# A change to a kernel

A Trainium2 kernel in raw Bass. Each change is traced through the code before it is run; then its result is given, and at the end why.

## The inputs

From the reference program:

~~~python
kernel_name = 'mk_decoder_preln_d1_seqx_r8_6d1da4'
~~~

The reference program's inputs, by name, type and shape:

~~~text
x: float32 [4, 512, 128]
ctx_1024: float32 [4, 77, 128]
mask_BxS2_ik0: int32 [4, 77]
L0_attn_Wq: float32 [128, 128]
L0_attn_bq: float32 [128]
L0_attn_Wk: float32 [128, 128]
L0_attn_bk: float32 [128]
L0_attn_Wv: float32 [128, 128]
L0_attn_bv: float32 [128]
L0_attn_Wo: float32 [128, 128]
L0_attn_bo: float32 [128]
L0_xattn_Wq: float32 [128, 128]
L0_xattn_bq: float32 [128]
L0_xattn_Wk: float32 [128, 128]
L0_xattn_bk: float32 [128]
L0_xattn_Wv: float32 [128, 128]
L0_xattn_bv: float32 [128]
L0_ffn_gate_weight: float32 [8, 128]
L0_ffn_w_gate: float32 [8, 64, 128]
L0_ffn_w_up: float32 [8, 64, 128]
L0_ffn_w_down: float32 [8, 128, 64]
L0_ffn_ws_gate: float32 [128, 128]
L0_ffn_ws_up: float32 [128, 128]
L0_ffn_ws_down: float32 [128, 128]
~~~

## The kernel

This version passes the check below. Parts that the changes do not touch are left out, as marked.

~~~python
import struct
from contextlib import ExitStack
import concourse.bass as bass
from concourse import mybir
ALU = mybir.AluOpType
ACT = mybir.ActivationFunctionType
AX_X = mybir.AxisListType.X
F32 = mybir.dt.float32
BF16 = mybir.dt.bfloat16
I32 = mybir.dt.int32
U32 = mybir.dt.uint32
P = 128
B = 4
N = 512
NT = N // P
H = 16
DK = P // H
NK = 77
E = 8
FC = 5
NPART = 3
QK = NPART * NPART * DK
ROWX = 96
KM = 96
KS = ROWX + NPART
KMX = ROWX + NPART
# ... lines 27 to 31 left out
START = 1
FAR = -1e30
MAX_TILES = [(qt, g, k) for qt, k in enumerate((4, 2, 1, 1)) for g in range(0, 4, k)]
NM = len(MAX_TILES)
XMAX_TILES = [(qt, h, n) for qt in range(NT) for h, n in ((0, 6), (6, 5), (11, 5))]
PIECES = ([[(g, 0, 0)] for g in range(4)]
          + [[(g, 1, 0), (g, 3, 384)] for g in range(4)]
          + [[(0, 2, 0), (1, 2, 256)], [(2, 2, 0), (3, 2, 256)]])
# ... lines 40 to 48 stand in the diff
def heads(half, e):
    return slice(8 * half + e, 8 * half + 8, 2)
def head(half, e, g):
    return 8 * half + 2 * g + e
def on_pool(t):
    return t % TPG in POOL_TILES
def set_tiles(s):
    return range(TPG * (s // 3) + SETS[s % 3][0], TPG * (s // 3) + SETS[s % 3][1])
# ... lines 57 to 60 left out
def first(b):
    return isinstance(b, int) and b == 0
BANK_USES = (4 + 4 * (NM + 1)) // 2
def front_uses(b):
    return 0 if first(b) else BANK_USES * b - 6
def max_uses(b, grp, last=False):
    if grp == 0:
        return BANK_USES * b + 2
    return BANK_USES * b + 8 + 6 * (grp - 1) + (2 if grp == 3 and not last else 0)
# ... lines 70 to 89 stand in the diff
            slot(i, s=b, c=None if first(b) else b - 1, last=last)
        for i in range(HEAD):
            slot(i, s=None if last else b + 1, c=b, e=None if first(b) else b - 1)
    for i in range(HEAD):
# ... lines 94 to 103 left out
def decoder_layer(nc, x, ctx_in, mask, wq, wk, wv, wo, wxq, wxk, wxv, bias_cols, bias_rows,
# ... lines 105 to 108 left out
    with ctx:
# ... lines 110 to 131 left out
        id_f = sb("id_f", [P, P])
        id_b = sb("id_b", [P, P], BF16)
        diag_f = sb("diag_f", [P, P])
        diag_b = sb("diag_b", [P, P], BF16)
        dec = sb("dec", [P, 3, N])
        sel_f = sb("sel_f", [P, 4, P])
        sel_b = sb("sel_b", [P, 4, P], BF16)
# ... lines 139 to 151 left out
        xn = sb("xn", [P, NT, P])
# ... lines 153 to 157 left out
        Qs = sb("Qs", [P, H, N], BF16)
        Ks = sb("Ks", [P, H, N], BF16)
        Vs = sb("Vs", [P, NT, H, 32])
        v_sb = sb("v_sb", [P, NT, P])
        mx = sb("mx", [P, NT, 4])
# ... lines 163 to 168 left out
        at = sb("at", [P, NT, P])
# ... lines 170 to 176 left out
        Kx = sb("Kx", [P, H, P], BF16)
        Vx = sb("Vx", [P, H, 32])
        statsx = sb("statsx", [P, NT, 6])
        mvx = sb("mvx", [P, NT, 2])
        vex = sb("vex", [P, NT])
        rstdx = sb("rstdx", [P, NT])
# ... lines 183 to 187 left out
        Qx = sb("Qx", [P, H, N], BF16)
# ... lines 189 to 193 left out
        Nx = sb("Nx", [P, 2, N])
        denx = sb("denx", [P, NT * 4, 2])
        atx = sb("atx", [P, NT, P])
        x2 = sb("x2", [P, NT, P])
# ... lines 198 to 207 left out
        comb_part = sb("comb_part", [P, NT, P // E, E], BF16)
        combT = sb("combT", [P, N], BF16)
        xe = sb("xe", [P, NT, P])
# ... lines 211 to 215 left out
        bank = [ctx.enter_context(nc.psum_tensor(f"bank{i}", [P, N], F32)) for i in range(8)]
        sc_bank = bank[0:2]
        mx_bank = bank[2:4]
        s_bank = bank[4]
        c_bank = bank[5:7]
        x_bank = bank[7]
# ... lines 222 to 229 left out
        s_ln = sem("s_ln")
# ... lines 231 to 233 left out
        s_tr = sem("s_tr")
# ... lines 235 to 237 left out
        stack_in = [sem("stack_in0"), sem("stack_in1")]
        max_ready = sem("max_ready")
        mb_free = [sem("mb_free0"), sem("mb_free1")]
        mx_split = sem("mx_split")
# ... lines 242 to 250 left out
        mask_rows = sem("mask_rows")
        ctx_in_s = sem("ctx_in_s")
        x_ln = sem("x_ln")
        x_rstd = sem("x_rstd")
        c_ready = sem("c_ready")
# ... lines 256 to 259 left out
        xk_in = sem("xk_in")
        xq_in = sem("xq_in")
# ... lines 262 to 264 left out
        xb_ready = sem("xb_ready")
        xb_free = sem("xb_free")
        x_norm = sem("x_norm")
        g_sig = sem("g_sig")
        g_step = sem("g_step")
        tanh_done = sem("tanh_done")
        gate_done = sem("gate_done")
# ... lines 272 to 282 left out
        def _(sp):
# ... lines 284 to 315 left out
            def stacks_in(b, half):
# ... lines 317 to 358 left out
            def x_max_rows(b):
                sp.wait_ge(xb_free, START + 8 * b + 1)
# ... lines 361 to 370 left out
            sp.wait_ge(mask_out, 16)
            def slot(i, s=None, c=None, e=None, last=False):
                if s is not None:
# ... lines 374 to 386 stand in the diff
                        stacks_in(s, 1)
                if c is not None:
                    if i == 1:
                        x_keys(c)
                    elif i == 3:
# ... lines 392 to 397 stand in the diff
            parts_out(0)
            stacks_in(0, 0)
            stacks_in(0, 1)
            s_max_rows(0, 0, False)
            batches(sp, slot)
            sp.wait_ge(y_out, START + 16 * B)
# ... lines 404 to 469 left out
        def _(act):
            act.wait_ge(w_in, 16 * N_W)
            def copy(dst, src, signal):
                act.activation(dst, src, ACT.Copy).then_inc(signal, 1)
            def s_front(b):
# ... lines 475 to 480 stand in the diff
                    act.wait_ge(s_split, START + 6 * b)
                    ps = mx_bank[1 - i]
                    act.activation(qk_f[:, i, :], ps[:, :], ACT.Identity, bias=bcol[:, i:i + 1])
                    act.activation(part[:, 0, :], ps[:, :], ACT.Identity, bias=bcol[:, i:i + 1])\
                       .then_inc(mb_free[1 - i], 1)
            def s_max_row(b, grp):
                act.wait_ge(mx_tr, START + 4 * b + grp + 1)
                act.wait_ge(max_row, START + 128 * b + 32 * grp)
                copy(mxT[:, :], mx_bank[1][0:NPART * 4, 0:N // 2].bitcast(BF16), mb_free[1])
            def s_exp(b, i, t):
                act.wait_ge(sc_ready, START + TILES * b + t + 1)
                act.wait_ge(pv_done, START + (max(i - 2, 0) if first(b) else SLOTS * b + i - 2))
                act.activation(Ps[:, t % TPG, :], sc_bank[t % 2][:, :], ACT.Exp, scale=SCALE)\
                   .then_inc(exp_done, 1)
            def s_out(b, half):
                act.wait_ge(pv_done, START + SLOTS * b + 6 * half + 6)
                if not first(b):
                    act.wait_ge(c_ready, START + c_written(b - 1, XMAX))
                copy(Nh[:, half, :], s_bank[:, :], sb_free)
# ... lines 500 to 516 stand in the diff
                   .then_inc(c_free[XQ % 2], 1)
            def c_max_row(b):
                act.wait_ge(xb_ready, START + 10 * b + 1)
                act.wait_ge(xmax_row, START + 32 * b)
                copy(mxxT[:, :], x_bank[0:NPART * H, 0:N // 2].bitcast(BF16), xb_free)
            def c_exp(b, t):
                u = XSCORE + t
                act.wait_ge(c_ready, START + c_written(b, u))
                act.wait_ge(xpv_done, START + 4 * b + max(t // 4 - 1, 0))
                act.activation(Px[:, t % 8, :], c_bank[u % 2][:, :], ACT.Exp, scale=SCALE)\
                   .then_inc(c_free[u % 2], 1)
            def c_out(b, half):
                act.wait_ge(xpv_done, START + 4 * b + 2 * half + 2)
                copy(Nx[:, half, :], x_bank[:, :], xb_free)
# ... lines 531 to 581 stand in the diff
        def _(dve):
            for stack in (Ks, Qx, Kx):
# ... lines 584 to 615 left out
            def norm_apply(src, m, r, dst, steps, at, scale_sem, scale_at):
# ... lines 617 to 622 left out
            def s_stats(b):
                dve.wait_ge(x_in, START + 16 * b + 16)
                norm_stats(xin, stats, mv, s_ln, 3 * b)
            def s_apply(b):
                dve.wait_ge(s_tr, START + b)
                norm_apply(xin, mv, rstd, xn, s_ln, 3 * b, s_rstd, 2 * b + 2)
            def s_front(b):
                n = front_uses(b)
                dve.wait_ge(scr_out, START + 48 * b)
                for i, part in ((0, q_part), (1, k_part)):
                    dve.wait_ge(mb_free[1 - i], START + n + 1 + i)
                    dve.tensor_tensor(qk_r[:, i, :], qk_f[:, i, :], part[:, 0, :], ALU.subtract)\
                       .then_inc(s_split, 1)
                for i, part in ((0, q_part), (1, k_part)):
                    dve.wait_ge(s_split, START + 6 * b + 1 + i)
                    dve.tensor_copy(part[:, 1, :], qk_r[:, i, :]).then_inc(s_split, 1)
                for i, part in ((0, q_part), (1, k_part)):
                    dve.wait_ge(s_split, START + 6 * b + 3 + i)
                    dve.tensor_tensor(part[:, 2, :], qk_r[:, i, :], part[:, 1, :], ALU.subtract)\
                       .then_inc(s_split, 1)
                dve.wait_ge(s_proj, START + 3 * b + 3)
# ... lines 644 to 661 stand in the diff
                    split(mx, mx_r, mx_part, mx_split, 16 * b + 4 * grp)
            def split(src, rest, part, steps, at):
                dve.tensor_copy(part[:, :, 0, :], src[:, :, :]).then_inc(steps, 1)
                dve.wait_ge(steps, START + at + 1)
                dve.tensor_tensor(rest[:, :, :], src[:, :, :], part[:, :, 0, :], ALU.subtract).then_inc(steps, 1)
                dve.wait_ge(steps, START + at + 2)
                dve.tensor_copy(part[:, :, 1, :], rest[:, :, :]).then_inc(steps, 1)
                dve.wait_ge(steps, START + at + 3)
                dve.tensor_tensor(part[:, :, 2, :], rest[:, :, :], part[:, :, 1, :], ALU.subtract)\
                   .then_inc(steps, 1)
            def s_decay(b, t):
                if not on_pool(t):
                    dve.wait_ge(exp_done, START + TILES * b + t + 1)
                    dve.tensor_tensor(Ps[:, t % TPG, :], Ps[:, t % TPG, :], dec[:, kind_of(t), :],
                                      ALU.mult).then_inc(dec_dve, 1)
            def normalise(b, half, ps, d, dst, ready, ready_at, steps, steps_at, free):
# ... lines 678 to 689 left out
            def s_tail(b, half):
                u = HALF[half]
                if half:
                    dve.wait_ge(c_free[HALF[0] % 2], START + c_uses(b, HALF[0]) + 1)
                normalise(b, half, c_bank[u % 2], den, at, c_ready, c_written(b, u), s_norm, 2 * b + half,
                          c_free[u % 2])
            def s_result(b):
                dve.wait_ge(c_ready, START + c_written(b, OUT_PROJ))
                dve.wait_ge(xb_done, START + b + 1)
                dve.wait_ge(x_norm, START + 3 * b)
                dve.tensor_tensor(x1[:, :, :], c_bank[OUT_PROJ % 2][:, :].rearrange("p (t d) -> p t d", d=P),
                                  xb[:, :, :], ALU.add).then_inc(c_free[OUT_PROJ % 2], 1)
            def c_keys(b):
# ... lines 703 to 715 left out
            def c_stats(b):
                dve.wait_ge(c_free[OUT_PROJ % 2], START + c_uses(b, OUT_PROJ) + 1)
                norm_stats(x1, statsx, mvx, x_ln, 6 * b)
            def c_apply(b):
                norm_apply(x1, mvx, rstdx, xn2, x_ln, 6 * b, x_rstd, 4 * b + 2)
            def c_front(b):
# ... lines 722 to 728 left out
            def c_max(b, n):
                qt, h, k = XMAX_TILES[n]
                u = XMAX + n
                dve.wait_ge(c_ready, START + c_written(b, u))
                dve.tensor_reduce(mxx[:, qt, h:h + k],
                                  c_bank[u % 2][:, 0:k * NK].rearrange("p (h k) -> p h k", k=NK),
                                  axis=AX_X, op=ALU.max, negate=True).then_inc(c_free[u % 2], 1)
            def c_max_split(b):
# ... lines 737 to 748 stand in the diff
                dve.wait_ge(x_norm, START + 3 * b + 3)
                norm_stats(x2, statsx, mvx, x_ln, 6 * b + 3)
            def routing(b):
                at = 12 * b
                dve.wait_ge(xb_free, START + 8 * b + 7)
                dve.tensor_scalar(sg[:, :, :], eg[:, :, :], 1.0, None, ALU.add).then_inc(g_step, 1)
                dve.wait_ge(g_step, START + at + 1)
                dve.reciprocal(eg[:, :, :], sg[:, :, :]).then_inc(g_step, 1)
                dve.wait_ge(g_step, START + at + 2)
# ... lines 758 to 760 left out
                last.then_inc(g_step, 1)
                dve.wait_ge(g_step, START + at + 3)
# ... lines 763 to 778 left out
                last.then_inc(g_step, 1)
                dve.wait_ge(g_step, START + at + 7)
                dve.tensor_tensor(comb_f[:, :, :], comb[:, 0], comb[:, 1], ALU.add).then_inc(g_step, 1)
                dve.wait_ge(g_step, START + at + 8)
                split(comb_f, comb_r, comb_part, g_step, at + 8)
            def expert(b, c):
                dve.wait_ge(tanh_done, START + FC * b + c + 1)
                dve.scalar_tensor_tensor(ga[:, :], th[:, :], 1.0, c_bank[0][:, :],
                                         ALU.add, ALU.mult).then_inc(c_free[0], 1)
                dve.wait_ge(c_ready, START + e_written(b, c, 1))
# ... lines 789 to 794 stand in the diff
                    dve.tensor_tensor(hm[:, c, :], hm[:, c, :], x_bank[:, :], ALU.mult)\
                       .then_inc(gate_done, 1)
            def result(b):
                dve.wait_ge(down_done, START + b + 1)
                dve.wait_ge(y_out, START + 16 * b)
# ... lines 800 to 862 stand in the diff
                mm(mx_bank[0][:, :], w_sb[:, WK, :], xnT[:, :]).then_inc(s_proj, 1)
                pe.wait_ge(mb_free[1], START + n + 1)
# ... lines 865 to 886 stand in the diff
                for t in range(NT):
                    ins = pe.transpose(mx_bank[1][:, P // 2 * t:P // 2 * (t + 1)].bitcast(BF16),
                                       mx_part[:, t].rearrange("p i h -> p (i h)"), id_b[:, :])
                ins.then_inc(mx_tr, 1)
            def s_scores(b, t):
                half, e = GROUPS[t // TPG]
# ... lines 893 to 904 left out
            def s_values(b, s):
                half, e = GROUPS[s // 3]
# ... lines 907 to 919 left out
            def c_use(b, u):
                pe.wait_ge(c_free[u % 2], START + c_uses(b, u))
                return c_bank[u % 2]
            def s_tail(b, half):
                pe.wait_ge(sb_free, START + 2 * b + 1 + half)
                ps = c_use(b, HALF[half])
                for t in range(NT):
                    last = pe.transpose(ps[:, P * t:P * t + P], Nh[:, half, P * t:P * t + P], id_f[:, :])
                last.then_inc(c_ready, 1)
            def s_at(b):
                pe.wait_ge(c_free[HALF[1] % 2], START + c_uses(b, HALF[1]) + 1)
                ps = c_use(b, AT)
                for t in range(NT):
                    last = pe.transpose(ps[:, P * t:P * t + P], at[:, t, :], id_f[:, :])
                last.then_inc(c_ready, 1)
            def s_out_proj(b):
                pe.wait_ge(c_free[AT % 2], START + c_uses(b, AT) + 1)
                ps = c_use(b, OUT_PROJ)
# ... lines 938 to 970 stand in the diff
                for t in range(NT):
                    last = pe.transpose(x_bank[:, P // 2 * t:P // 2 * (t + 1)].bitcast(BF16),
                                        mxx_part[:, t].rearrange("p i h -> p (i h)"), id_b[:, :])
                last.then_inc(xb_ready, 1)
            def c_score(b, t):
                if t == 0:
                    pe.wait_ge(xmax_row, START + 32 * b + 32)
                h = head(t // 8, t // 4 % 2, t % 4)
                ps = c_use(b, XSCORE + t)
                mm(ps[:, :], Kx[0:KSX, h, :], Qx[0:KSX, h, :]).then_inc(c_ready, 1)
            def c_values(b, v):
                for k in range(2):
                    pe.wait_ge(c_free[k], START + c_uses(b, XSCORE + 4 * v) + 2)
                if v % 2 == 0:
                    pe.wait_ge(xb_free, START + 8 * b + 1 + v // 2)
                for g in range(4):
# ... lines 987 to 1004 stand in the diff
                last.then_inc(xb_ready, 1)
            def expert(b, c):
# ... lines 1007 to 1025 stand in the diff
                for t in range(NT):
                    for c in range(FC):
                        last = mm(x_bank[:, P * t:P * t + P], hm[:, c, P * t:P * t + P], wd_sb[:, c, :],
                                  start=c == 0, stop=c == FC - 1)
                last.then_inc(down_done, 1)
            pe.wait_ge(w_in, 16 * N_W)
            pe.wait_ge(mask_in, 48)
# ... lines 1033 to 1092 stand in the diff
    import concourse.bacc as bacc
    from concourse.bass_utils import run_bass_kernel_spmd as run
    a = {k: np.ascontiguousarray(v) for k, v in inputs.items()}
# ... lines 1096 to 1125 left out
~~~

## The check

Each version is built for the chip and then run in the instruction-level simulator with its race detector on. The run must end, and the outputs must be finite and agree with the reference within bounds. A version can fail by a data race, a semaphore race, a deadlock, NaN or inf, wrong values, a read of memory that it has not written, or a refusal by the build. The simulator fills memory that was never written with NaN and refuses most reads of bytes that still belong to an earlier tile.

## Change 1, to the kernel above

~~~diff
--- before.py
+++ after.py
@@ -40,9 +40,12 @@
 SETS = [(0, 4), (4, 8), (8, 10)]
 GROUPS = [(half, e) for half in range(2) for e in range(2)]
 SLOTS = 3 * len(GROUPS)
-HEAD = SLOTS // 4
-X_SCORES = {7: (0,), 8: (1, 2), 9: (3,)}
-EXPERTS = {1: (0, 1), 2: (2, 3, 4)}
+STEPS = 4
+HEAD = SLOTS // 3
+X_MAX = {(4, 3): (0, 1), (5, 1): (2, 3), (5, 2): (4, 5), (5, 3): (6, 7), (6, 0): (8, 9), (6, 1): (10, 11)}
+X_SCORES = {(7, 2): (0,), (7, 3): (1,), (8, 0): (2, 3), (8, 1): (4, 5), (8, 2): (6, 7), (8, 3): (8, 9),
+            (9, 0): (10,), (9, 1): (11,), (9, 2): (12,), (9, 3): (13,), (10, 0): (14,), (10, 1): (15,)}
+X_VALUES = {(8, 2): 0, (9, 0): 1, (9, 3): 2, (10, 3): 3}
 TPG = len(PIECES)
 TILES = TPG * len(GROUPS)
 POOL_TILES = (0, 3, 5, 8)
@@ -70,20 +73,33 @@
 C_USES = 36
 CT, KV, AT, OUT_PROJ, XNT, XQ, XMAX, XSCORE = 1, 2, 4, 5, 6, 7, 8, 20
 HALF = (0, 3)
+BETWEEN = (4, 6, 6, 7, 7)
 def pairs_before(b, u):
-    return 0 if first(b) else 0 if u < 5 else 2 if u == 5 else FC
+    return 0 if first(b) else sum(n <= u for n in BETWEEN)
 def c_uses(b, u):
     return (0 if first(b) else (C_USES // 2 + FC) * b - FC) + u // 2 + pairs_before(b, u)
 def c_written(b, u):
     return (0 if first(b) else (C_USES + 2 * FC) * b - 2 * FC) + u + 2 * pairs_before(b, u) + 1
 def between(b, c):
-    return 0 if isinstance(b, int) and b == B - 1 else 5 if c < 2 else 6
+    return 0 if isinstance(b, int) and b == B - 1 else BETWEEN[c]
 def e_uses(b, c, k):
     return (C_USES // 2 + FC) * (b + 1) - FC + (between(b, c) + 1 - k) // 2 + c
 def e_written(b, c, k):
     return (C_USES + 2 * FC) * (b + 1) - 2 * FC + between(b, c) + 2 * c + k + 1
-def max_part(i):
-    return (range(0, NM // 2), range(NM // 2, NM), range(0))[i % 3]
+def s_tiles(i, j):
+    tiles = set_tiles(i)
+    return tiles[j:j + 1] if i % 3 < 2 else tiles if j == 0 else ()
+def maxima(i, j):
+    if i % 3 < 2:
+        return (3 + 4 * (i % 3) + j,)
+    if i == 5:
+        return range(3) if j == 3 else ()
+    return (j - 1,) if j else ()
+def max_group(s, i):
+    grp = i // 3 + 1 + (i % 3 == 2)
+    return s + grp // 4, grp % 4
+def max_stage(i, last):
+    return not (last and i >= SLOTS - 4)
 def batches(engine, slot):
     def body(b, last=False):
         for i in range(HEAD, SLOTS):
@@ -374,13 +390,11 @@
                     if i % 3 == 2 and not (last and i == 11):
                         s_max_rows(s + (i == 11), (i // 3 + 1) % 4, last)
                     if not last:
-                        if i == 3:
+                        if i == 4:
                             load_x(s + 1)
-                        elif i == 5:
+                        elif i == 6:
                             parts_out(s + 1)
-                        elif i == 6:
-                            stacks_in(s + 1, 0)
-                    if i == 11:
+                    if i == 10:
                         load_ctx(s)
                         mask_row(s)
                     elif i == 0 and not first(s):
@@ -392,6 +406,8 @@
                         x_queries(c)
                     elif i == 6:
                         x_max_rows(c)
+                if s is not None and not last and i == 6:
+                    stacks_in(s + 1, 0)
                 if e is not None and i == HEAD - 1:
                     store_y(e)
             load_x(0)
@@ -475,6 +491,7 @@
                 act.wait_ge(s_tr, START + b + 1)
                 act.wait_ge(s_proj, START + 3 * b)
                 copy(xnT[:, :], mx_bank[0][:, :], mb_free[0])
+            def s_queries_keys(b):
                 for i, part in ((0, q_part), (1, k_part)):
                     act.wait_ge(s_proj, START + 3 * b + 1 + i)
                     act.wait_ge(scr_out, START + 48 * b)
@@ -500,17 +517,19 @@
             def s_at(b):
                 act.wait_ge(c_ready, START + c_written(b, AT))
                 copy(atT[:, :], c_bank[AT % 2][:, :], c_free[AT % 2])
-            def c_keys(b):
+            def c_context(b):
                 act.wait_ge(c_ready, START + c_written(b, CT))
                 copy(cT[:, :], c_bank[CT % 2][:, 0:NK], c_free[CT % 2])
+            def c_keys(b):
                 act.wait_ge(c_ready, START + c_written(b, KV))
                 act.wait_ge(xscr_out, START + 48 * b)
                 act.activation(kx_f[:, :], c_bank[KV % 2][:, 0:NK], ACT.Identity, bias=bcol[:, 3:4])
                 act.activation(kx_part[:, 0, :], c_bank[KV % 2][:, 0:NK], ACT.Identity, bias=bcol[:, 3:4])\
                    .then_inc(kx_ready, 1)
-            def c_front(b):
+            def c_norm(b):
                 act.wait_ge(c_ready, START + c_written(b, XNT))
                 copy(xn2T[:, :], c_bank[XNT % 2][:, :], c_free[XNT % 2])
+            def c_queries(b):
                 act.wait_ge(c_ready, START + c_written(b, XQ))
                 act.activation(qx_f[:, :], c_bank[XQ % 2][:, :], ACT.Identity, bias=bcol[:, 2:3])
                 act.activation(qx_part[:, 0, :], c_bank[XQ % 2][:, :], ACT.Identity, bias=bcol[:, 2:3])\
@@ -531,51 +550,70 @@
             def experts_in(b):
                 act.wait_ge(xb_ready, START + 10 * b + 4)
                 copy(xeT[:, :], x_bank[:, :], xb_free)
+            def logits(b):
                 act.wait_ge(xb_ready, START + 10 * b + 5)
                 act.activation(eg[:, :, :], x_bank[:, 0:NT * E].rearrange("p (t e) -> p t e", e=E),
                                ACT.Exp, scale=-1.0).then_inc(xb_free, 1)
             def expert(b, c):
                 act.wait_ge(c_ready, START + e_written(b, c, 0))
                 act.activation(th[:, :], c_bank[0][:, :], ACT.Tanh, scale=0.5).then_inc(tanh_done, 1)
-                if c == 0:
-                    act.wait_ge(xb_ready, START + 10 * b + 6)
-                    copy(combT[0:NPART * E, :], x_bank[0:NPART * E, 0:N // 2].bitcast(BF16), xb_free)
+            def weights(b):
+                act.wait_ge(xb_ready, START + 10 * b + 6)
+                copy(combT[0:NPART * E, :], x_bank[0:NPART * E, 0:N // 2].bitcast(BF16), xb_free)
             def slot(i, s=None, c=None, e=None, last=False):
-                if s is not None and i % 3 == 2 and not (last and i == 11):
-                    s_max_row(s + (i == 11), (i // 3 + 1) % 4)
-                if c is not None:
-                    if i == 6:
-                        c_max_row(c)
-                    elif i == 9:
-                        c_out(c, 0)
-                s_tiles = [] if s is None else list(set_tiles(i))
-                c_tiles = [] if c is None else [4 * x + j for x in X_SCORES.get(i, ()) for j in range(4)]
-                for j in range(max(len(s_tiles), len(c_tiles))):
-                    if j < len(s_tiles):
-                        s_exp(s, i, s_tiles[j])
-                    if j < len(c_tiles):
-                        c_exp(c, c_tiles[j])
-                if s is not None:
-                    if i == 6:
-                        s_out(s, 0)
-                    elif i == 5 and not last:
-                        s_front(s + 1)
-                if c is not None:
-                    if i == 0:
-                        s_out(c, 1)
-                        c_keys(c)
-                    elif i == 1:
-                        s_at(c)
-                    elif i == 3:
-                        c_front(c)
-                    elif i == 10:
-                        c_out(c, 1)
-                if e is not None:
-                    if i == 0:
-                        experts_in(e)
-                    for k in EXPERTS.get(i, ()):
-                        expert(e, k)
+                for j in range(STEPS):
+                    at = (i, j)
+                    if s is not None:
+                        for t in s_tiles(i, j):
+                            s_exp(s, i, t)
+                        if i % 3 == 2 and j == 0 and not (last and i == 11):
+                            s_max_row(s + (i == 11), (i // 3 + 1) % 4)
+                        if at == (6, 2):
+                            s_out(s, 0)
+                        elif not last:
+                            if at == (5, 1):
+                                s_front(s + 1)
+                            elif at == (5, 2):
+                                s_queries_keys(s + 1)
+                    if c is not None:
+                        for t in X_SCORES.get(at, ()):
+                            c_exp(c, t)
+                        if at == (0, 2):
+                            s_out(c, 1)
+                            c_context(c)
+                        elif at == (0, 3):
+                            c_keys(c)
+                        elif at == (1, 1):
+                            s_at(c)
+                        elif at == (2, 3):
+                            c_norm(c)
+                        elif at == (3, 1):
+                            c_queries(c)
+                        elif at == (6, 3):
+                            c_max_row(c)
+                        elif at == (9, 1):
+                            c_out(c, 0)
+                        elif at == (10, 3):
+                            c_out(c, 1)
+                    if e is not None:
+                        if at == (0, 1):
+                            experts_in(e)
+                        elif at == (0, 3):
+                            logits(e)
+                        elif at == (1, 0):
+                            expert(e, 0)
+                        elif at == (1, 2):
+                            weights(e)
+                        elif at == (2, 0):
+                            expert(e, 1)
+                        elif at == (2, 1):
+                            expert(e, 2)
+                        elif at == (2, 3):
+                            expert(e, 3)
+                        elif at == (3, 0):
+                            expert(e, 4)
             s_front(0)
+            s_queries_keys(0)
             s_max_row(0, 0)
             batches(act, slot)
         @block.vector
@@ -644,18 +682,17 @@
                 dve.wait_ge(v_in, START + b)
                 dve.tensor_copy(v_sb[:, :, :], mx_bank[1][:, :].rearrange("p (t d) -> p t d", d=P))\
                    .then_inc(mb_free[1], 1)
-            def s_max(b, grp, part, last):
+            def s_max(b, grp, n, last):
                 base = max_uses(b, grp, last)
-                for n in part:
-                    qt, g, k = MAX_TILES[n]
-                    dve.wait_ge(max_ready, START + 4 * NM * b + NM * grp + n + 1)
-                    if n == 0:
-                        dve.wait_ge(mx_split, START + 16 * b + 4 * grp)
-                    w = P * (qt + 1)
-                    dve.tensor_reduce(mx[:, qt, g:g + k],
-                                      mx_bank[n % 2][:, 0:k * w].rearrange("p (h k) -> p h k", k=w),
-                                      axis=AX_X, op=ALU.max, negate=True).then_inc(mb_free[n % 2], 1)
-                if NM - 1 in part:
+                qt, g, k = MAX_TILES[n]
+                dve.wait_ge(max_ready, START + 4 * NM * b + NM * grp + n + 1)
+                if n == 0:
+                    dve.wait_ge(mx_split, START + 16 * b + 4 * grp)
+                w = P * (qt + 1)
+                dve.tensor_reduce(mx[:, qt, g:g + k],
+                                  mx_bank[n % 2][:, 0:k * w].rearrange("p (h k) -> p h k", k=w),
+                                  axis=AX_X, op=ALU.max, negate=True).then_inc(mb_free[n % 2], 1)
+                if n == NM - 1:
                     dve.wait_ge(mb_free[0], START + base + (NM + 1) // 2)
                     dve.wait_ge(mb_free[1], START + base + NM // 2)
                     dve.wait_ge(mx_tr, START + 4 * b + grp)
@@ -737,12 +774,12 @@
                 for k in range(2):
                     dve.wait_ge(c_free[k], START + c_uses(b, XSCORE))
                 split(mxx, mxx_r, mxx_part, xmx_split, 4 * b)
-            def c_tail(b):
-                for half in range(2):
-                    if half:
-                        dve.wait_ge(xb_free, START + 8 * b + 4)
-                    normalise(b, half, x_bank, denx, atx, xb_ready, 10 * b + 2 + half, x_norm,
-                              3 * b + half, xb_free)
+            def c_tail(b, half):
+                if half:
+                    dve.wait_ge(xb_free, START + 8 * b + 4)
+                normalise(b, half, x_bank, denx, atx, xb_ready, 10 * b + 2 + half, x_norm,
+                          3 * b + half, xb_free)
+            def c_result(b):
                 dve.wait_ge(xb_free, START + 8 * b + 5)
                 dve.wait_ge(y_ready, START + b)
                 dve.tensor_tensor(x2[:, :, :], x1[:, :, :], atx[:, :, :], ALU.add).then_inc(x_norm, 1)
@@ -789,6 +826,7 @@
                 dve.wait_ge(c_free[0], START + e_uses(b, c, 0) + 1)
                 dve.scalar_tensor_tensor(hm[:, c, :], ga[:, :], 0.5, c_bank[1][:, :],
                                          ALU.mult, ALU.mult).then_inc(c_free[1], 1)
+            def expert_weight(b, c):
                 if c < FC - 1:
                     dve.wait_ge(xb_ready, START + 10 * b + 7 + c)
                     dve.wait_ge(c_free[1], START + e_uses(b, c, 1) + 1)
@@ -800,63 +838,91 @@
                 dve.tensor_tensor(yo[:, :, :], x_bank[:, :].rearrange("p (t d) -> p t d", d=P), x2[:, :, :],
                                   ALU.add).then_inc(y_ready, 1)
             def slot(i, s=None, c=None, e=None, last=False):
-                tiles = [] if s is None else list(set_tiles(i))
-                maxima = [] if s is None or last and i > 8 else list(max_part(i))
-                for j in range(max(len(tiles) + 1, len(maxima))):
-                    if j < len(maxima):
-                        s_max(s + (i > 8), (i // 3 + 1) % 4, maxima[j:j + 1], last)
-                    if 0 < j <= len(tiles):
-                        s_decay(s, tiles[j - 1])
-                if c is not None and i == 5:
-                    for n in range(len(XMAX_TILES)):
-                        c_max(c, n)
-                    c_max_split(c)
-                if s is not None and not last:
-                    if i == 4:
-                        s_stats(s + 1)
-                        s_apply(s + 1)
-                    elif i == 5:
-                        s_front(s + 1)
-                if c is not None:
-                    if i == 0:
-                        s_tail(c, 0)
-                        c_keys(c)
-                    elif i == 1:
-                        s_tail(c, 1)
-                    elif i == 2:
-                        s_result(c)
-                        c_stats(c)
-                    elif i == 3:
-                        c_apply(c)
-                        c_front(c)
-                    elif i == 11:
-                        c_tail(c)
-                if e is not None:
-                    if i == 0:
-                        norm_apply(x2, mvx, rstdx, xe, x_ln, 6 * e + 3, x_rstd, 4 * e + 4)
-                        routing(e)
-                    for k in EXPERTS.get(i, ()):
-                        expert(e, k)
-                    if i == HEAD - 1:
-                        result(e)
+                for j in range(STEPS):
+                    at = (i, j)
+                    if s is not None:
+                        if max_stage(i, last):
+                            for n in maxima(i, j):
+                                s_max(*max_group(s, i), n, last)
+                        if j:
+                            for t in s_tiles(i, j - 1):
+                                s_decay(s, t)
+                        if j == STEPS - 1:
+                            for t in s_tiles(i, j):
+                                s_decay(s, t)
+                        if not last:
+                            if at == (4, 3):
+                                s_stats(s + 1)
+                            elif at == (5, 0):
+                                s_apply(s + 1)
+                            elif at == (5, 3):
+                                s_front(s + 1)
+                    if c is not None:
+                        for n in X_MAX.get(at, ()):
+                            c_max(c, n)
+                        if at == (0, 1):
+                            s_tail(c, 0)
+                        elif at == (0, 3):
+                            c_keys(c)
+                        elif at == (1, 0):
+                            s_tail(c, 1)
+                        elif at == (2, 0):
+                            s_result(c)
+                            c_stats(c)
+                        elif at == (2, 2):
+                            c_apply(c)
+                        elif at == (3, 2):
+                            c_front(c)
+                        elif at == (6, 1):
+                            c_max_split(c)
+                        elif at == (11, 0):
+                            c_tail(c, 0)
+                        elif at == (11, 2):
+                            c_tail(c, 1)
+                            c_result(c)
+                    if e is not None:
+                        if at == (0, 0):
+                            norm_apply(x2, mvx, rstdx, xe, x_ln, 6 * e + 3, x_rstd, 4 * e + 4)
+                        elif at == (0, 3):
+                            routing(e)
+                        elif at == (1, 1):
+                            expert(e, 0)
+                        elif at == (1, 3):
+                            expert_weight(e, 0)
+                        elif at == (2, 1):
+                            expert(e, 1)
+                            expert_weight(e, 1)
+                        elif at == (2, 2):
+                            expert(e, 2)
+                            expert_weight(e, 2)
+                        elif at == (3, 0):
+                            expert(e, 3)
+                            expert_weight(e, 3)
+                        elif at == (3, 1):
+                            expert(e, 4)
+                        elif at == (3, 3):
+                            result(e)
             s_stats(0)
             s_apply(0)
             s_front(0)
-            s_max(0, 0, range(NM), False)
+            for n in range(NM):
+                s_max(0, 0, n, False)
+            for n in range(3):
+                s_max(0, 1, n, False)
             batches(dve, slot)
         @block.tensor
         def _(pe):
             def mm(dst, lhsT, rhs, start=True, stop=True):
                 return pe.matmul(dst, lhsT, rhs, start=start, stop=stop, skip_group_check=True)
-            def s_front(b, part):
+            def s_front(b):
                 n = front_uses(b)
-                if part == 0:
-                    pe.wait_ge(s_ln, START + 3 * b + 3)
-                    pe.wait_ge(mb_free[0], START + n)
-                    for t in range(NT):
-                        last = pe.transpose(mx_bank[0][:, P * t:P * t + P], xn[:, t, :], id_f[:, :])
-                    last.then_inc(s_tr, 1)
-                    return
+                pe.wait_ge(s_ln, START + 3 * b + 3)
+                pe.wait_ge(mb_free[0], START + n)
+                for t in range(NT):
+                    last = pe.transpose(mx_bank[0][:, P * t:P * t + P], xn[:, t, :], id_f[:, :])
+                last.then_inc(s_tr, 1)
+            def s_project(b):
+                n = front_uses(b)
                 pe.wait_ge(mb_free[0], START + n + 1)
                 pe.wait_ge(mb_free[1], START + n)
                 mm(mx_bank[1][:, :], w_sb[:, WQ, :], xnT[:, :]).then_inc(s_proj, 1)
@@ -865,22 +931,20 @@
                 for t in range(NT):
                     last = mm(mx_bank[1][:, P * t:P * t + P], xnT[:, P * t:P * t + P], w_sb[:, WV, :])
                 last.then_inc(s_proj, 1)
-            def s_max(b, grp, part, last):
+            def s_max(b, grp, n, last):
                 half, e = GROUPS[grp]
-                base = max_uses(b, grp, last)
-                for n in part:
-                    qt, g0, k = MAX_TILES[n]
-                    w = P * (qt + 1)
-                    if n == 0:
-                        pe.wait_ge(stack_in[half], START + 96 * b + 96)
-                    pe.wait_ge(mb_free[n % 2], START + base + n // 2)
-                    for i in range(k):
-                        h = head(half, e, g0 + i)
-                        mm(mx_bank[n % 2][:, w * i:w * i + w], Qs[0:KM, h, P * qt:P * qt + P],
-                           Ks[0:KM, h, 0:w], stop=False)
-                        ins = mm(mx_bank[n % 2][:, w * i + w - P:w * i + w], id_b[:, :], diag_b[:, :],
-                                 start=False)
-                    ins.then_inc(max_ready, 1)
+                qt, g0, k = MAX_TILES[n]
+                w = P * (qt + 1)
+                if n == 0:
+                    pe.wait_ge(stack_in[half], START + 96 * b + 96)
+                pe.wait_ge(mb_free[n % 2], START + max_uses(b, grp, last) + n // 2)
+                for i in range(k):
+                    h = head(half, e, g0 + i)
+                    mm(mx_bank[n % 2][:, w * i:w * i + w], Qs[0:KM, h, P * qt:P * qt + P],
+                       Ks[0:KM, h, 0:w], stop=False)
+                    ins = mm(mx_bank[n % 2][:, w * i + w - P:w * i + w], id_b[:, :], diag_b[:, :],
+                             start=False)
+                ins.then_inc(max_ready, 1)
             def s_max_turn(b, grp, last):
                 pe.wait_ge(mx_split, START + 16 * b + 4 * grp + 4)
                 pe.wait_ge(mb_free[1], START + max_uses(b, grp, last) + NM // 2)
@@ -938,33 +1002,36 @@
                 for t in range(NT):
                     last = mm(ps[:, P * t:P * t + P], atT[:, P * t:P * t + P], w_sb[:, WO, :])
                 last.then_inc(c_ready, 1)
-            def c_keys(b):
+            def c_context(b):
                 ps = c_use(b, CT)
                 pe.wait_ge(ctx_in_s, START + 16 * b + 16)
                 pe.transpose(ps[:, 0:NK], cin[:, :], id_f[0:NK, 0:NK]).then_inc(c_ready, 1)
+            def c_keys(b):
                 pe.wait_ge(c_free[CT % 2], START + c_uses(b, CT) + 1)
                 ps = c_use(b, KV)
                 mm(ps[:, 0:NK], w_sb[:, WXK, :], cT[:, :])
                 mm(ps[0:NK, P:2 * P], cT[:, :], w_sb[:, WXV, :]).then_inc(c_ready, 1)
-            def c_front(b):
+            def c_norm(b):
                 pe.wait_ge(x_ln, START + 6 * b + 3)
                 ps = c_use(b, XNT)
                 for t in range(NT):
                     last = pe.transpose(ps[:, P * t:P * t + P], xn2[:, t, :], id_f[:, :])
                 last.then_inc(c_ready, 1)
+            def c_queries(b):
                 pe.wait_ge(c_free[XNT % 2], START + c_uses(b, XNT) + 1)
                 ps = c_use(b, XQ)
                 mm(ps[:, :], w_sb[:, WXQ, :], xn2T[:, :]).then_inc(c_ready, 1)
-            def c_max(b):
-                pe.wait_ge(xk_in, START + 48 * b + 48)
-                pe.wait_ge(mask_rows, START + 48 * b + 48)
-                pe.wait_ge(xq_in, START + 48 * b + 48)
-                for n, (qt, h0, k) in enumerate(XMAX_TILES):
-                    ps = c_use(b, XMAX + n)
-                    for i in range(k):
-                        last = mm(ps[:, NK * i:NK * i + NK], Qx[0:KMX, h0 + i, P * qt:P * qt + P],
-                                  Kx[0:KMX, h0 + i, 0:NK])
-                    last.then_inc(c_ready, 1)
+            def c_max(b, n):
+                if n == 0:
+                    pe.wait_ge(xk_in, START + 48 * b + 48)
+                    pe.wait_ge(mask_rows, START + 48 * b + 48)
+                    pe.wait_ge(xq_in, START + 48 * b + 48)
+                qt, h0, k = XMAX_TILES[n]
+                ps = c_use(b, XMAX + n)
+                for i in range(k):
+                    last = mm(ps[:, NK * i:NK * i + NK], Qx[0:KMX, h0 + i, P * qt:P * qt + P],
+                              Kx[0:KMX, h0 + i, 0:NK])
+                last.then_inc(c_ready, 1)
             def c_max_turn(b):
                 pe.wait_ge(xmx_split, START + 4 * b + 4)
                 pe.wait_ge(y_ready, START + b)
@@ -987,18 +1054,18 @@
                     last = mm(x_bank[32 * g:32 * g + 32, :], Vx[:, head(v // 2, v % 2, g), :],
                               Px[:, 4 * (v % 2) + g, :], start=v % 2 == 0, stop=v % 2 == 1)
                 last.then_inc(xpv_done, 1)
-            def c_tail(b):
-                for half in range(2):
-                    pe.wait_ge(xb_free, START + 8 * b + 3 + half)
-                    for t in range(NT):
-                        last = pe.transpose(x_bank[:, P * t:P * t + P], Nx[:, half, P * t:P * t + P], id_f[:, :])
-                    last.then_inc(xb_ready, 1)
+            def c_tail(b, half):
+                pe.wait_ge(xb_free, START + 8 * b + 3 + half)
+                for t in range(NT):
+                    last = pe.transpose(x_bank[:, P * t:P * t + P], Nx[:, half, P * t:P * t + P], id_f[:, :])
+                last.then_inc(xb_ready, 1)
             def experts_in(b):
                 pe.wait_ge(x_ln, START + 6 * b + 6)
                 pe.wait_ge(xb_free, START + 8 * b + 5)
                 for t in range(NT):
                     last = pe.transpose(x_bank[:, P * t:P * t + P], xe[:, t, :], id_f[:, :])
                 last.then_inc(xb_ready, 1)
+            def logits(b):
                 pe.wait_ge(xb_free, START + 8 * b + 6)
                 for t in range(NT):
                     last = mm(x_bank[:, E * t:E * t + E], xeT[:, P * t:P * t + P], gate_sb[:, :])
@@ -1007,19 +1074,19 @@
                 for k, w in enumerate((wg_sb, wu_sb)):
                     pe.wait_ge(c_free[k], START + e_uses(b, c, k))
                     mm(c_bank[k][:, :], w[:, P * c:P * c + P], xeT[:, :]).then_inc(c_ready, 1)
-                if c == 0:
-                    pe.wait_ge(g_step, START + 12 * b + 12)
-                    pe.wait_ge(xb_free, START + 8 * b + 7)
-                    for t in range(NT):
-                        last = pe.transpose(x_bank[:, P // 2 * t:P // 2 * (t + 1)].bitcast(BF16),
-                                            comb_part[:, t].rearrange("p i e -> p (i e)"), id_b[:, :])
-                    last.then_inc(xb_ready, 1)
-                if c < FC - 1:
-                    if c:
-                        pe.wait_ge(gate_done, START + 4 * b + c)
-                    else:
-                        pe.wait_ge(xb_free, START + 8 * b + 8)
-                    mm(x_bank[:, :], sel_b[:, c, :], combT[:, :]).then_inc(xb_ready, 1)
+            def weights(b):
+                pe.wait_ge(g_step, START + 12 * b + 12)
+                pe.wait_ge(xb_free, START + 8 * b + 7)
+                for t in range(NT):
+                    last = pe.transpose(x_bank[:, P // 2 * t:P // 2 * (t + 1)].bitcast(BF16),
+                                        comb_part[:, t].rearrange("p i e -> p (i e)"), id_b[:, :])
+                last.then_inc(xb_ready, 1)
+            def expert_weight(b, c):
+                if c:
+                    pe.wait_ge(gate_done, START + 4 * b + c)
+                else:
+                    pe.wait_ge(xb_free, START + 8 * b + 8)
+                mm(x_bank[:, :], sel_b[:, c, :], combT[:, :]).then_inc(xb_ready, 1)
             def experts_out(b):
                 pe.wait_ge(gate_done, START + 4 * b + 4)
                 pe.wait_ge(c_free[1], START + e_uses(b, FC - 1, 1) + 1)
@@ -1033,60 +1100,84 @@
             pe.wait_ge(preset, 3)
             pe.wait_ge(set_up, 1)
             def slot(i, s=None, c=None, e=None, last=False):
-                tiles = [] if s is None else list(set_tiles(i))
-                maxima = [] if s is None or last and i > 8 else list(max_part(i))
-                if s is not None and i % 3 == 2 and not (last and i == 11):
-                    s_max_turn(s + (i == 11), (i // 3 + 1) % 4, last)
-                if c is not None and i == 6:
-                    c_max_turn(c)
-                c_sets = () if c is None else X_SCORES.get(i, ())
-                c_tiles = [4 * x + j for x in c_sets for j in range(4)]
-                if c is not None and i in (9, 10):
-                    c_values(c, i - 7)
-                for j in range(max(len(maxima), len(tiles), len(c_tiles), 3)):
-                    if j < len(tiles):
-                        s_scores(s, tiles[j])
-                    if j < len(maxima):
-                        s_max(s + (i > 8), (i // 3 + 1) % 4, maxima[j:j + 1], last)
-                    if j < len(c_tiles):
-                        c_score(c, c_tiles[j])
-                    if j == 1:
-                        if i == 0 and c is not None:
+                for j in range(STEPS):
+                    at = (i, j)
+                    if s is not None:
+                        for t in s_tiles(i, j):
+                            s_scores(s, t)
+                        if i and j == (1 if i % 3 < 2 else 0):
+                            s_values(s, i - 1)
+                        if i % 3 == 2 and j == 0 and not (last and i == 11):
+                            s_max_turn(s + (i == 11), (i // 3 + 1) % 4, last)
+                        if not last:
+                            if at == (5, 1):
+                                s_front(s + 1)
+                            elif at == (5, 2):
+                                s_project(s + 1)
+                        if max_stage(i, last):
+                            for n in maxima(i, j):
+                                s_max(*max_group(s, i), n, last)
+                    if c is not None:
+                        for n in X_MAX.get(at, ()):
+                            c_max(c, n)
+                        if at in X_VALUES:
+                            c_values(c, X_VALUES[at])
+                        for t in X_SCORES.get(at, ()):
+                            c_score(c, t)
+                        if at == (0, 0):
+                            s_tail(c, 0)
+                        elif at == (0, 1):
                             s_values(c, SLOTS - 1)
-                        elif i and s is not None:
-                            s_values(s, i - 1)
-                    if c is not None and i == 8 and j in (3, 7):
-                        c_values(c, j // 4)
-                if s is not None and not last and i == 5:
-                    s_front(s + 1, 0)
-                if c is not None and i == 5:
-                    c_max(c)
-                if s is not None and not last and i == 5:
-                    s_front(s + 1, 1)
-                if c is not None:
-                    if i == 0:
-                        s_tail(c, 0)
-                        c_keys(c)
-                    elif i == 1:
-                        s_tail(c, 1)
-                        s_at(c)
-                    elif i == 2:
-                        s_out_proj(c)
-                    elif i == 3:
-                        c_front(c)
-                    elif i == 11:
-                        c_tail(c)
-                if e is not None:
-                    if i == 0:
-                        experts_in(e)
-                    for k in EXPERTS.get(i, ()):
-                        expert(e, k)
-                    if i == HEAD - 1:
-                        experts_out(e)
-            s_front(0, 0)
-            s_front(0, 1)
-            s_max(0, 0, range(NM), False)
+                            c_context(c)
+                        elif at == (0, 2):
+                            c_keys(c)
+                        elif at == (0, 3):
+                            s_tail(c, 1)
+                        elif at == (1, 1):
+                            s_at(c)
+                        elif at == (1, 3):
+                            s_out_proj(c)
+                        elif at == (2, 3):
+                            c_norm(c)
+                        elif at == (3, 1):
+                            c_queries(c)
+                        elif at == (6, 3):
+                            c_max_turn(c)
+                        elif at == (11, 0):
+                            c_tail(c, 0)
+                        elif at == (11, 2):
+                            c_tail(c, 1)
+                    if e is not None:
+                        if at == (0, 0):
+                            experts_in(e)
+                        elif at == (0, 2):
+                            logits(e)
+                        elif at == (1, 0):
+                            expert(e, 0)
+                        elif at == (1, 2):
+                            weights(e)
+                        elif at == (1, 3):
+                            expert_weight(e, 0)
+                        elif at == (2, 0):
+                            expert(e, 1)
+                            expert_weight(e, 1)
+                        elif at == (2, 1):
+                            expert(e, 2)
+                            expert_weight(e, 2)
+                        elif at == (2, 3):
+                            expert(e, 3)
+                            expert_weight(e, 3)
+                        elif at == (3, 0):
+                            expert(e, 4)
+                        elif at == (3, 2):
+                            experts_out(e)
+            s_front(0)
+            s_project(0)
+            for n in range(NM):
+                s_max(0, 0, n, False)
             s_max_turn(0, 0, False)
+            for n in range(3):
+                s_max(0, 1, n, False)
             batches(pe, slot)
 def kernel(**inputs):
     import numpy as np
~~~

### Trace

1. Hunks in order.
 - Constants: `STEPS = 4`, `HEAD` 3 to 4; tables `X_MAX`, `X_SCORES`, `X_VALUES`.
 - `BETWEEN` replaces the expert placement in `pairs_before`/`between`; `max_part` becomes `s_tiles`, `maxima`, `max_group`, `max_stage`.
 - SP: `load_x` at 4, `parts_out` at 6, `stacks_in(s + 1, 0)` after `x_max_rows`, `load_ctx`/`mask_row` at 10.
 - ACT: `s_front`, `c_keys`, `c_front`, `experts_in` and `expert` are divided; new step order.
 - DVE: `s_max` takes one n; `c_tail`, `expert` divided; new step order; prologue adds group 1, n = 0..2.
 - PE: the same divisions; new step order; prologue likewise. Banks touched are `mx_bank`, `c_bank`, `x_bank`, `s_bank`, `sc_bank`; semaphores `mb_free`, `c_free`, `xb_free`, `sb_free`, `exp_done` and their partners. No new buffer or operand.

2. Does the c_bank count still match PE's order? PE with c and e: u0 at (0,0), u1 (0,1), u2 (0,2), u3 (0,3), expert 0 at (1,0), u4 (1,1), u5 (1,3), experts 1 and 2 at (2,0) and (2,1), u6 (2,3), expert 3 at (2,3) after the c branch, expert 4 (3,0), u7 (3,1). Experts therefore follow 4, 6, 6, 7, 7 uses, which is `BETWEEN`. For expert 1, `e_uses` adds (6+1)//2 + 1 = 4 on bank 0 (u0, u2, u4, expert 0) and 6//2 + 1 = 4 on bank 1 (u1, u3, u5, expert 0). The counts agree.

3. Does the cross part keep its order? `c_values` 0 at (8,2) needs exps 0..3, issued at (7,2), (7,3), (8,0). Exp 8 at (8,3) waits `xpv_done` 4b+1, given by (8,2). Values 2 at (9,3) waits `xb_free` 8b+2, from `c_out(c, 0)` at ACT (9,1), which follows values 1 at PE (9,0). Values 3 at (10,3) has exps 12..15 from (9,2) to (10,1). These are ordered without a cycle.

4. Maxima numbering: `MAX_TILES` holds 1+2+4+4 = 11, so NM = 11. Slot 0 gives n = 3..6 of group 1, slot 1 gives 7..10, slot 2 gives 0..2 of group 2 at j = 1..3, slots 3 and 4 finish group 2. Slot 5 gives `range(3)` of group 3 all at j = 3. Slots 6 and 7 finish it; slot 8 starts group 0 of s+1; slot 11 starts group 1 of s+1, matching the prologue. Every n is covered once.

5. Bank counts on `mb_free`, above START, with s = 0 not last. `BANK_USES` = (4+48)//2 = 26. The front uses each bank twice (2). Groups 0, 1, 2 use each bank six times, bank 1 by five odd tiles plus the turn: 8, 14, 20. `front_uses(1)` = 26 − 6 = 20. `max_uses(0, 3, False)` = 8 + 12 + 2 = 22. So the front of batch 1 must be used and freed between group 2's turn and group 3. On PE: turn of group 2 at (5,0), `s_front` (5,1), `s_project` (5,2), group 3 at (5,3). PE's order agrees with the numbers.

6. Who frees the front's uses? Bank 0: ACT's `copy(xnT[:, :], mx_bank[0][:, :], mb_free[0])` at (5,1) gives 21, the K activation at (5,2) gives 22. Bank 1: the Q activation at (5,2) gives 21. The V projection in `mx_bank[1]` is freed only by DVE, in its `s_front`: `dve.tensor_copy(v_sb[:, :, :], mx_bank[1][:, :]...)` with `.then_inc(mb_free[1], 1)`, giving 22.

7. Is that DVE copy ahead of everything that needs 22? DVE's `slot` at (5,3) runs, in text order, `for n in maxima(i, j): s_max(...)` with n = 0, 1, 2, then decays, and only then `elif at == (5, 3): s_front(s + 1)`. By hand:
 - n = 0: PE waits `mb_free[0]` for 22 + 0, met by ACT's K copy. PE fills bank 0, DVE reduces it, `mb_free[0]` = 23.
 - n = 1: PE's `pe.wait_ge(mb_free[n % 2], START + max_uses(b, grp, last) + n // 2)` needs `mb_free[1]` ≥ 22. It stands at 21, the V copy not having run.
 - DVE meanwhile sits at `dve.wait_ge(max_ready, START + 4 * NM * b + NM * grp + n + 1)` = 33 + 2 = 35, which only PE's n = 1 matmul gives.
 So PE waits for DVE's `s_front(1)`, which stands behind the DVE wait for PE's n = 1.

8. Could some other increment lift `mb_free[1]` to 22? Its increments are the Q activation, the V copy, odd-n reductions and `s_max_row`. Odd reductions of group 3 need PE's n = 1. The next `s_max_row` is slot 8, behind PE's turn there. ACT has already passed (5,2). No other engine is printed as touching it. The prologue does not do it either: there `s_front(0)` precedes `s_max` on DVE. Could DVE skip ahead? The Trainium skill's PSUM page gives the VectorE queue as strict FIFO, and its tensor page says that only LDWEIGHTS is pulled ahead on PE while matmuls keep program order. Neither engine can step past its wait.

9. Is slot 5 reached with `last` false? `batches` runs `range(HEAD, SLOTS)` = 4..11 with s = b; batch 0 of B = 4 is not last, so (5,3) occurs in the first body. In slots 0 to 4 of batch 0 the c and e branches are absent, and maxima pair PE and DVE at equal steps: PE at (2,1) has `stack_in[1]` from the prologue's `stacks_in(0, 1)`. At (5,0) and (5,1) DVE's `s_apply(1)` precedes PE's transpose wait, and `s_stats(1)` at (4,3) has `load_x(1)` from SP slot 4, whose inner waits are left out. Nothing earlier shows a fault.

10. SP moves: `mask_row(s)` at slot 10 now runs while scores of c may still read `Kx`; its waits are in left-out lines, so it stays open. It lies after slot 5 in any case.

11. Weighing: the cycle in step 7 holds on every schedule, in the first batch, before any output is stored. The other candidates are later or closed. The forecast is a hang, with PE stuck on `mb_free[1]` and DVE on `max_ready`.

Verdict before the run: it deadlocks (chance of passing: 3 in 100).

### Result

The version deadlocked.

~~~text
DeadlockException: Deadlock detected!
simulate(): machine quiescent with 31 timeline(s) still parked — deadlock:
  core 0 I-185: parked on SemWait { wait: SyncWait { sync_type: semaphore, id: 113, ant_name: Some("s_split"), wait_mode: sem_ge_imm, wait_value: Some(13), wait_reg: None }, receive_overhead_ns: 0 }
  core 0 I-1875: parked on SemWait { wait: SyncWait { sync_type: semaphore, id: 117, ant_name: Some("max_ready"), wait_mode: sem_ge_imm, wait_value: Some(36), wait_reg: None }, receive_overhead_ns: 7 }
  core 0 I-3650: parked on SemWait { wait: SyncWait { sync_type: semaphore, id: 119, ant_name: Some("mb_free1"), wait_mode: sem_ge_imm, wait_value: Some(23), wait_reg: None }, receive_overhead_ns: 29 }
[cut]
~~~

## Trying a fix

Step 7's cycle is the fault. The message's `mb_free1` at 23 is PE's n = 1 wait, START + 22; `max_ready` at 36 is DVE's, START + 35. The `s_split` wait for 13 is likely SP's `parts_out(1)`. The V copy must precede group 3's maxima on DVE.

~~~diff
--- before.py
+++ after.py
@@ -856,5 +856,5 @@
                             elif at == (5, 0):
                                 s_apply(s + 1)
-                            elif at == (5, 3):
+                            elif at == (5, 2):
                                 s_front(s + 1)
                     if c is not None:
~~~

At (5,2) DVE's front waits only for ACT's Q and K activations and PE's projections, also at (5,2), for `v_in`, and for earlier copies out. The V copy then lifts `mb_free[1]` to START + 22 before group 3. `c_max` 4 and 5 still follow it, as they follow `s_project` on PE. No count changes. The risk is a fault hidden in later slots, above all the earlier `mask_row` and moved stack loads, whose waits are left out. Chance of passing: 82 in 100.

The patched version passed the check.

The run confirms that the cycle is gone and that no later slot fails this check; the patched version was not run on a chip. The patch cures the fault and keeps the finer steps. It puts DVE's front ahead of `c_max` 4 and 5; before the patch they preceded it, so the forecast's "still follow it" is wrong for DVE. The forecast's "waits only for" is too narrow: DVE also waits for its own `s_split` steps. Giving `parts_out(1)` as the parked `s_split` wait guessed at left-out lines.

## Why change 1 failed

Rule, from the code: a wait placed ahead, on one in-order queue, of the increment it indirectly needs never ends. The PSUM page gives VectorE as strict FIFO and matmuls program order, so a chip would hang too (not run). Before the change, `s_front(s + 1)` stood in slot 5 and group 3's first tile in slot 6, so the V copy preceded every reduction of that group.

The trace in hindsight. The trace's forecast was right. Step 7 decided it, with the counts of steps 5 and 6. Step 8's exclusion of other increments holds for the printed lines. Step 9 leaned on left-out inner waits of `load_x(1)`; the parked values show that slot 5 was reached. Step 10's doubt about `mask_row(s)` at slot 10 was not settled by the failing run, which stopped earlier; the patched version keeps that placement and passes the check, which says nothing of a chip.

To carry over. When work is rescheduled into finer steps on several engines, compare for each step the order in which producer and consumer queues use a shared bank: the release counted before a use must not stand behind a wait for that use on the releasing queue.
